# A change to a kernel

A Trainium2 kernel in Tile. Each change is traced through the code before it is run; then its result is given, and at the end why.

## The inputs

The reference program's inputs, by name, type and shape:

~~~text
x: float32 [625, 512]
src: int32 [20625]
dst: int32 [20625]
edge_type_4: int32 [20625]
edge_weight: float32 [20625]
L0_gnn_W_self: float32 [512, 512]
L0_gnn_b_self: float32 [512]
L0_gnn_W_rel: float32 [4, 512, 512]
L0_gnn_b_rel: float32 [4, 512]
L0_gnn_ln1_g: float32 [512]
L0_gnn_ln1_b: float32 [512]
L0_gnn_ln2_g: float32 [512]
L0_gnn_ln2_b: float32 [512]
L0_gnn_W_ffn1: float32 [512, 1024]
L0_gnn_b_ffn1: float32 [1024]
L0_gnn_W_ffn2: float32 [1024, 512]
L0_gnn_b_ffn2: float32 [512]
~~~

## The kernel

This version passes the check below. Parts that the changes do not touch are left out, as marked.

~~~python
from contextlib import ExitStack
import math
import concourse.bass as bass
import concourse.tile as tile
from concourse import mybir
from concourse.masks import make_identity
from concourse._compat import with_exitstack
F32 = mybir.dt.float32
F32R = mybir.dt.float32r
I32 = mybir.dt.int32
BF16 = mybir.dt.bfloat16
AF = mybir.ActivationFunctionType
ALU = mybir.AluOpType
P = 128
class EdgePlan:
    def __init__(self, n_nodes, n_tiles, n_free, nb):
        per_node = 1.0 + n_free / n_nodes
        def edge_of(node, sign):
            q = min(node, n_nodes) / n_nodes
            return node * per_node + sign * (4.0 * math.sqrt(n_free * q * (1.0 - q)) + 1.0)
        self.window = []
        for j in range(n_tiles):
            lo = max((n for n in range(n_nodes) if edge_of(n, 1) <= j * P), default=0)
            hi = min((n for n in range(n_nodes) if edge_of(n, -1) > j * P + P - 1), default=n_nodes)
            self.window.append((lo, hi))
        self.s1, self.s8 = round(P / per_node), round(8 * P / per_node)
        starts = [self.s8 * (j // 8) + self.s1 * (j % 8) for j in range(n_tiles)]
        self.base = min(w[0] - s for w, s in zip(self.window, starts))
# ... lines 29 to 34 stand in the diff
    N, D = out.shape
    R = w_rel.shape[0]
    F = w_ffn1.shape[1]
    NT = edges.shape[2]
    NB = -(-N // P)
    NP = NB * P
    KD = D // P
    KF = F // P
    EPS = 1e-5
    ep = EdgePlan(N, NT, n_edges - N, NB)
    plan = ep.blocks
    NC = R * NB
    HOTS = 4
    OUTER = (0, NB - 1)
    tiles_of = {b: [j for j in range(NT) if plan[j] == [b]] for b in OUTER}
    outer = [(b, tiles_of[b][0], len(tiles_of[b])) for b in OUTER]
    def window(b, j):
        return max(ep.window[j][0], b * P), min(ep.window[j][1], (b + 1) * P)
    PE, DVE, ACT = mybir.EngineType.PE, mybir.EngineType.DVE, mybir.EngineType.Activation
    const = ctx.enter_context(tc.tile_pool(name="const", bufs=1))
    work = ctx.enter_context(tc.tile_pool(name="work", bufs=2))
    dram = ctx.enter_context(tc.tile_pool(name="dram", bufs=1, space=bass.MemoryType.DRAM))
    ps = ctx.enter_context(tc.tile_pool(name="ps", bufs=4, space=bass.MemoryType.PSUM))
    ps_acc = ctx.enter_context(tc.tile_pool(name="ps_acc", bufs=3, space=bass.MemoryType.PSUM))
    ps_one = ctx.enter_context(tc.tile_pool(name="ps_one", bufs=1, space=bass.MemoryType.PSUM))
    early_stack = ctx.enter_context(ExitStack())
    early = early_stack.enter_context(tc.tile_pool(name="early", bufs=1))
    xs = const.tile([P, NB, D], F32, name="xs")
# ... lines 63 to 66 left out
    bf1 = const.tile([P, KF], F32, name="bf1")
    w1_sb = const.tile([P, KD, F], F32, name="w1_sb")
    w2_sb = const.tile([P, KF, D], F32, name="w2_sb")
# ... lines 70 to 75 left out
        for k0, k1 in ks:
# ... lines 77 to 80 left out
        nc.sync.dma_start(to, bass.AP(tensor=rows_in.tensor, offset=rows_in.offset + n0,
                                      ap=[[0, P], [1, n1 - n0]]))
# ... lines 83 to 94 left out
    def later_loads(r):
        if r == 0:
            load_wr(2)
            nc.sync.dma_start(ws_sb, w_self.rearrange("(k p) n -> p k n", p=P))
            nc.sync.dma_start(bf1, bf1_in)
# ... lines 100 to 102 left out
        if r == 2:
            nc.sync.dma_start(w2_sb, w_ffn2.rearrange("(k p) n -> p k n", p=P))
    bself_bc, g1_bc, b1_bc, g2_bc, b2_bc, bf2_bc = (
        rows[:, i * D:(i + 1) * D] for i in range(6))
    zeros = const.tile([P, D], BF16, name="zeros")
    nc.vector.memset(zeros, 0.0)
    ident = const.tile([P, P], F32, name="ident")
    make_identity(nc, ident)
    ones = const.tile([P, 1], F32, name="ones")
    nc.vector.memset(ones, 1.0)
    gelu_of = const.tile([P, 1], F32, name="gelu_of")
    half = const.tile([P, 1], F32, name="half")
    nc.vector.memset(half, -0.5)
    rs_col = const.tile([P, 1], F32, name="rs_col")
    nc.vector.memset(rs_col, -8192.0)
    node_row = const.tile([P, NP], F32, name="node_row")
# ... lines 119 to 125 stand in the diff
        mv = work.tile([P, 2], F32, tag="mv", name=f"mv_{name}", bufs=HOTS)
        nc.vector.bn_aggr(mv, st)
        t = work.tile([P, 3], F32, tag="rs", name=f"rs_{name}", bufs=HOTS)
# ... lines 129 to 155 stand in the diff
        rstd = rsqrt_pow(t, False)
        nb_ = work.tile([P, 1], F32, tag="nb", name=f"nb_{i}", bufs=4)
        nc.vector.tensor_scalar(nb_, mean, rstd, -1.0, op0=ALU.mult, op1=ALU.mult)
        for c in (slice(0, D // 2), slice(D // 2, D)) if i == 0 else (slice(0, D),):
            nc.scalar.activation(z[:, i, c], xs[:, i, c], AF.Relu, bias=nb_, scale=rstd)
    table = dram.tile([R * NP, D], F32, name="table")
    KEPT = 5
    kept = {}
    def table_rows(r, i, between=None):
        p = ps.tile([P, D], F32, tag="ps", name=f"pt_{r}_{i}")
        for k in range(KD):
            if k == KD // 2 and between:
                between()
            nc.tensor.matmul(p, hT[:, k, i * P:(i + 1) * P], wr_sb[r][:, k, :],
                             start=(k == 0), stop=(k == KD - 1))
        c = r * NB + i
        if c >= NC - KEPT:
            m = kept[c] = const.tile([P, D], F32, name=f"m_{c}")
        else:
            m = early.tile([P, D], F32, tag="msg", name=f"m_{c}", bufs=3)
        nc.vector.tensor_add(m, p, brel_bc[:, r * D:(r + 1) * D])
        row0 = r * NP + i * P
        nc.sync.dma_start(table[row0:row0 + P, :], m)
    def self_part(i):
        p = []
        def half_of(k0):
            if k0 == 0:
                p.append(ps.tile([P, D], F32, tag="ps", name=f"pz_{i}"))
# ... lines 184 to 193 stand in the diff
    wgt = ed[:, 3, :].bitcast(F32)
    row_i = const.tile([P, NT], I32, name="row_i")
    n_out = const.tile([1, 1], I32, name="n_out")
    lim = early.tile([P, 4, NT], F32, name="lim")
    limits = []
    for j in range(NT):
        b0, b1 = plan[j][0], plan[j][-1]
        limits.append(window(b0, j) if b0 == b1 and b0 in OUTER else (b0 * P, (b1 + 1) * P))
    def set_limits(a):
        j0 = 0
        for j in range(1, NT + 1):
            if j == NT or limits[j][a] != limits[j0][a]:
                nc.gpsimd.memset(lim[:, a, j0:j], float(limits[j0][a]))
                j0 = j
    def edge_columns():
        nc.vector.scalar_tensor_tensor(row_i, typ_f, float(NP), src_f, op0=ALU.mult, op1=ALU.add)
    def count_outside():
        nc.vector.tensor_tensor(lim[:, 0, :], dst_f, lim[:, 0, :], op=ALU.is_lt)
        nc.vector.tensor_tensor(lim[:, 1, :], dst_f, lim[:, 1, :], op=ALU.is_ge)
        nc.vector.tensor_scalar(lim[:, 3, :], lim[:, 2, :], float(ep.width), None, op0=ALU.is_ge)
        nc.vector.tensor_scalar(lim[:, 2, :], lim[:, 2, :], 0.0, None, op0=ALU.is_lt)
        cnt = const.tile([P, 1], F32, name="cnt")
        nc.vector.reduce_sum(cnt, lim.rearrange("p a t -> p (a t)"), axis=mybir.AxisListType.X)
        def total():
            pcnt = ps.tile([P, D], F32, tag="ps", name="pcnt")
            nc.tensor.matmul(pcnt[0:1, 0:1], cnt, ones, start=True, stop=True)
            nc.vector.tensor_copy(n_out, pcnt[0:1, 0:1])
        return total
    NE = sum(n for _, _, n in outer)
    GW = D // NC
    outer_tiles = [(b, j) for b, j0, n in outer for j in range(j0, j0 + n)]
    bank_of = []
    for b, j in outer_tiles:
        lo, hi = window(b, j)
# ... lines 228 to 232 left out
    key = early.tile([P, 3, NE], F32, name="key")
    sums_w = {}
# ... lines 235 to 238 left out
    def outer_columns():
# ... lines 240 to 242 left out
        for b, j0, n in outer:
            to, at = slice(k, k + n), slice(j0, j0 + n)
# ... lines 245 to 253 left out
        for _, j0, n in outer:
            to, at = slice(k, k + n), slice(j0, j0 + n)
# ... lines 256 to 261 left out
    def empty_bank(k):
        b, n0, n1 = bank_of[k]
        p, t = bank[-1], early.tile([P, D], F32, tag="sum", name=f"sum_{b}_{n0}", bufs=3)
        if b not in sums_w:
            sums_w[b] = const.tile([P, NC, P], F32, name=f"sums_w{b}")
# ... lines 267 to 279 left out
        end = bank_of[k + 1][1] if k + 1 < NE and bank_of[k + 1][0] == b else n1
# ... lines 281 to 285 left out
    def outer_hots(k0, n):
        oh = early.tile([P, 2, P], F32, tag="os", name=f"os_{k0}", bufs=2)
# ... lines 288 to 291 left out
        for k in range(k0, k0 + n):
            b, j = outer_tiles[k]
            lo, hi = window(b, j)
            if first_of_bank(k):
                hi = bank_of[k][2]
            for part in range(2):
                nc.scalar.activation(ohw[:, k - k0, part, :], oh[:, k - k0, :], AF.Copy,
                                     scale=w2[:, part, k:k + 1].bitcast(F32))
            ow = early.tile([P, GW * NC], F32R, tag="od", name=f"od_{k}", bufs=OD)
# ... lines 301 to 304 left out
    def outer_sums(k0, n, ohw, ows):
        for k, ow in zip(range(k0, k0 + n), ows):
            _, n0, n1 = bank_of[k]
            lo, hi = window(*outer_tiles[k])
            last = k + 1 == NE or first_of_bank(k + 1)
            if first_of_bank(k):
                bank.append(ps_acc.tile([P, D], F32, tag="acc", name=f"bank_{k}"))
            for part in range(2):
                start = part == 0 and first_of_bank(k)
                end = n1 if start else hi
# ... lines 315 to 318 left out
    rdeg = const.tile([P, NB], F32, name="rdeg")
    W = ep.width
# ... lines 321 to 323 left out
    dst_mod = const.tile([P, NT], F32, name="dst_mod")
# ... lines 325 to 340 left out
    def degree_hots(j0, nj, rel, row_w, w3):
        oc = work.tile([P, nj, W], BF16, tag="oc", name=f"oc_{j0}", bufs=HOTS)
        nc.vector.tensor_tensor(oc, rel[:, j0:j0 + nj].unsqueeze(2).to_broadcast([P, nj, W]),
                                row_w.unsqueeze(1).to_broadcast([P, nj, W]), op=ALU.is_equal)
        return j0, nj, oc, w3
    pdeg = {}
    def degree_sums(j0, nj, oc, w3):
        for j in range(j0, j0 + nj):
            s = ep.starts[j]
            lo, hi = max(s, 0), min(s + W, NP)
            for q in range(lo // D, (hi - 1) // D + 1):
                a, z_ = max(lo, q * D), min(hi, (q + 1) * D)
                if q not in pdeg:
                    pool, tag = (ps_one, "one") if q == 0 else (ps, "ps")
                    pdeg[q] = pool.tile([P, D], F32, tag=tag, name=f"pdeg_{q}")
                    nc.tensor.matmul(pdeg[q][:3, :], zeros[:, :3], zeros, start=True, stop=False)
                last = j == NT - 1 or ep.starts[j + 1] >= (q + 1) * D
                nc.tensor.matmul(pdeg[q][:3, a - q * D:z_ - q * D], w3[:, j, :], oc[:, j - j0, a - s:z_ - s],
                                 start=False, stop=last)
    dg = const.tile([3, NP], F32, name="dg")
    def degree_end():
        for q, p in pdeg.items():
            n = min(D, NP - q * D)
            nc.vector.tensor_copy(dg[:, q * D:q * D + n], p[:3, :n])
        def spread_rows():
            pr = ps.tile([P, D], F32, tag="ps", name="pr")
            for b in range(NB):
                nc.tensor.matmul(pr[:, b:b + 1], dg[:, b * P:(b + 1) * P], ones[:3, :], start=True, stop=True)
# ... lines 369 to 445 stand in the diff
        nc.sync.dma_start(out[b * P:b * P + whole, c], o[:whole, c])
# ... lines 447 to 457 stand in the diff
    for _, _, n in outer:
        groups += [(k + a, min(2, n - a)) for a in range(0, n, 2)]
        k += n
    with tc.manual_schedule(engines={PE, DVE, ACT, mybir.EngineType.Pool}):
        stats = variance(xs[:, 0, :], "x0")
        def next_norm(i):
            nonlocal stats
            if i < NB:
                pre_norm(i, *stats)
            if i + 1 < NB:
                stats = variance(xs[:, i + 1, :], f"x{i + 1}")
        warm = ps_one.tile([P, D], F32, tag="one", name="warm")
        for _ in range(WARM):
            nc.tensor.matmul(warm, zeros[:, :P], zeros, start=True, stop=True)
        next_norm(0)
        hots, hots_1, made = [], [], 0
# ... lines 474 to 477 left out
        for r in range(R):
            for i in range(NB):
# ... lines 480 to 482 left out
                table_rows(r, i, next_transposed if r == 0 and i + 1 < NB else None)
# ... lines 484 to 487 left out
                for _ in range(2):
                    if (r, i) >= (0, 2) and groups:
                        hots_1.append(outer_hots(*groups.pop(0)))
                if (r, i) == (0, NB - 1):
                    set_limits(1)
                if (r, i) == (1, 0):
                    nc.scalar.activation(gelu_of, ones, AF.Gelu)
                if (r, i) == (2, 0):
                    edge_columns()
                    cols = degree_columns()
                if r == 3:
                    nc.vector.tensor_add(z[:, i, :], z[:, i, :], bself_bc)
                    nc.vector.tensor_add(xs[:, i, :], xs[:, i, :], b2_bc)
                if (r, i) == (3, 0):
                    for g_bc in (g1_bc, g2_bc):
                        nc.vector.tensor_scalar(g_bc, g_bc, 1.0 / RS, None, op0=ALU.mult)
                if hots and (r, i) > (2, 2):
                    degree_sums(*hots.pop(0))
                if r >= 2 and i > 0 and made < len(chunks):
                    hots.append(degree_hots(*chunks[made], *cols))
                    made += 1
                if (r, i) == (2, NB - 1):
                    total_outside = count_outside()
            later_loads(r)
        for made_ in hots_1:
            outer_sums(*made_)
        for made_ in hots:
            degree_sums(*made_)
# ... lines 516 to 664 stand in the diff
        nc.vector.memset(z, 0.0)
        with tc.For_i(0, NT, 1) as j:
            gi = const.tile([P, 1], I32, name="gi")
            nc.vector.tensor_copy(gi, row_i[:, bass.ds(j, 1)])
# ... lines 669 to 675 stand in the diff
            go = const.tile([P, NP], F32, tag="T", name="go")
            nc.vector.tensor_scalar(go, node_row, gw[:, 0:1], gw[:, 1:2],
                                    op0=ALU.is_equal, op1=ALU.mult)
            pd = ps.tile([P, D], F32, tag="ps", name="pd")
            for b in range(NB):
                pg = ps_one.tile([P, D], F32, tag="one", name=f"pg{b}")
                nc.tensor.matmul(pg[:NG], go[:, b * NG:(b + 1) * NG], gm, start=True, stop=True)
                nc.vector.tensor_add(z[:NG, b, :], z[:NG, b, :], pg[:NG])
                nc.tensor.matmul(pd[:NG, b:b + 1], go[:, b * NG:(b + 1) * NG], ones, start=True, stop=True)
            nc.vector.tensor_add(dg[:NG], dg[:NG], pd[:NG, :NB])
        nc.vector.tensor_scalar(dg, dg, 1.0, None, op0=ALU.max)
        nc.vector.reciprocal(dg, dg)
        with tc.For_i(0, NB, 1) as b:
            zb = edge.tile([P, D], F32, tag="ms", name="zb", bufs=MS)
            nc.sync.dma_start(zb, z_kept[bass.ds(b * NG, P), :])
            xb = edge.tile([P, D], F32, tag="ms", name="xb", bufs=MS)
            nc.sync.dma_start(xb, x[bass.ds(b * NG, P), :])
            nc.vector.tensor_add(xb, xb, b2_bc)
            rd = work.tile([P, 1], F32, tag="rd", name="rd")
            nc.vector.tensor_copy(rd, dg[:, bass.ds(b, 1)])
# ... lines 696 to 710 stand in the diff
_OUTS = [((625, 512), "float32")]
def kernel(**inputs):
    import numpy as _np
    import concourse.bacc as _bacc
    from concourse.bass_utils import run_bass_kernel_spmd as _run
    nc = _bacc.Bacc("TRN2", target_bir_lowering=False, num_devices=1)
    a = {k: _np.ascontiguousarray(v) for k, v in inputs.items()}
    n_nodes = a["x"].shape[0]
    n_edges = a["src"].shape[0]
    nt = -(-n_edges // P)
    def tiled(v, fill):
        v = _np.concatenate([v, _np.full(nt * P - n_edges, fill, v.dtype)])
        return v.reshape(nt, P).T
    edges = _np.ascontiguousarray(_np.stack([
        tiled(a["src"], 0), tiled(a["dst"], n_nodes - 1), tiled(a["edge_type_4"], 0),
        tiled(a["edge_weight"], 0).view(_np.int32)], axis=1))
    x = _np.concatenate([a["x"], _np.zeros((-n_nodes % P, a["x"].shape[1]), a["x"].dtype)])
    rows = _np.concatenate([a[k].reshape(-1) for k in _ROWS])[None]
    bf1 = _np.ascontiguousarray(a["L0_gnn_b_ffn1"].reshape(-1, P).T)
    arrays, args = {}, []
    for name, v in [("x", x), ("edges", edges), *((k, a[k]) for k in _WS), ("rows", rows), ("bf1", bf1)]:
        arrays[f"in_{name}_dram"] = v
        args.append(nc.dram_tensor(f"in_{name}_dram", v.shape, mybir.dt.from_np(v.dtype), kind="ExternalInput").ap())
    for i, (shape, dtype) in enumerate(_OUTS):
        dt = mybir.dt.from_np(_np.dtype(dtype))
        args.append(nc.dram_tensor(f"out_{i}_dram", shape, dt, kind="ExternalOutput").ap())
# ... lines 737 to 740 left out
~~~

## The check

Each version is built for the chip and then run in the instruction-level simulator with its race detector on. The run must end, and the outputs must be finite and agree with the reference within bounds. A version can fail by a data race, a semaphore race, a deadlock, NaN or inf, wrong values, a read of memory that it has not written, or a refusal by the build. The simulator fills memory that was never written with NaN and refuses most reads of bytes that still belong to an earlier tile. Tile gives a tile its slot at its first write; tiles of one tag take their slots in the order in which the code first writes them, while other ready work may be reordered; a deadlock over slots is found when the kernel is built.

## Change 1, to the kernel above

~~~diff
--- before.py
+++ after.py
@@ -29,6 +29,62 @@
         self.width = max(w[1] - s for w, s in zip(self.window, starts)) - self.base
         self.starts = [s + self.base for s in starts]
         self.blocks = [[b for b in range(nb) if lo < (b + 1) * P and hi > b * P] for lo, hi in self.window]
+class Plan:
+    class Op:
+        pass
+    def __init__(self, buffers):
+        self.buffers, self.ops = dict(buffers), []
+    def op(self, engine, us, fn, after=(), take=(), give=(), lag=0.08, rank=None, order=False):
+        o = Plan.Op()
+        o.engine, o.us, o.fn, o.take, o.give, o.lag, o.rank = engine, us, fn, list(take), list(give), lag, rank
+        if engine == "PE":
+            o.lag = max(lag, 0.25)
+        o.after = [(a, a.us if order and a.engine == engine else a.us + (0.0 if a.engine == engine == "PE" else a.lag))
+                   for a in after if a is not None]
+        o.n, o.at, o.nexts = len(self.ops), None, []
+        for a, _ in o.after:
+            a.nexts.append(o)
+        self.ops.append(o)
+        return o
+    def emit(self):
+        for o in reversed(self.ops):
+            o.tail = o.us + o.lag + max((b.tail for b in o.nexts), default=0.0)
+        order = self.times()
+        for o in order:
+            if o.fn:
+                o.fn()
+    def times(self):
+        left, order, t = list(self.ops), [], 0.0
+        free, buffers, back = {"POOL": 3.8}, dict(self.buffers), []
+        key = lambda o: (o.rank if o.rank else (4, -o.tail), o.n)
+        while left:
+            for e in [e for e in back if e[0] <= t + 1e-6]:
+                back.remove(e)
+                buffers[e[1]] += 1
+            can = {}
+            for o in left:
+                if free.get(o.engine, 0.0) > t + 1e-6 or any(buffers[k] < o.take.count(k) for k in o.take):
+                    continue
+                if any(a.at is None or a.at + d > t + 1e-6 for a, d in o.after):
+                    continue
+                if o.engine not in can or key(o) < key(can[o.engine]):
+                    can[o.engine] = o
+            for o in can.values():
+                if any(buffers[k] < o.take.count(k) for k in o.take):
+                    continue
+                o.at = t
+                for k in o.take:
+                    buffers[k] -= 1
+                back += [(t + o.us + o.lag, k) for k in o.give]
+                free[o.engine] = t + o.us
+                left.remove(o)
+                order.append(o)
+            if not can:
+                times = [e[0] for e in back] + list(free.values())
+                times += [max(a.at + d for a, d in o.after) for o in left
+                          if o.after and all(a.at is not None for a, _ in o.after)]
+                t = min(x for x in times if x > t + 1e-6)
+        return order
 @with_exitstack
 def gnn_layer(ctx, tc, x, edges, w_self, w_rel, w_ffn1, w_ffn2, rows_in, bf1_in, out, n_edges):
     nc = tc.nc
@@ -119,7 +175,7 @@
     nc.gpsimd.iota(node_row, pattern=[[1, NP]], base=0, channel_multiplier=0,
                    allow_small_or_imprecise_dtypes=True)
     def variance(in_, name):
-        st = work.tile([P, 6], F32, tag="bn", name=f"st_{name}")
+        st = work.tile([P, 6], F32, tag="bn", name=f"st_{name}", bufs=HOTS)
         nc.vector.bn_stats(st, in_)
         return aggregate(st, name)
     def aggregate(st, name):
@@ -129,27 +185,20 @@
         nc.vector.tensor_scalar(t[:, 0:1], mv[:, 1:2], EPS, None, op0=ALU.add)
         return mv[:, 0:1], t
     RS = -8192.0
-    def rsqrt_scaled(t):
-        v, y, a = (t[:, j:j + 1] for j in range(3))
-        nc.vector.tensor_scalar(y.bitcast(I32), v.bitcast(I32), 1, None, op0=ALU.logical_shift_right)
-        nc.vector.tensor_scalar(y.bitcast(I32), y.bitcast(I32), -1.0, float(0x5F3759DF),
-                                op0=ALU.mult, op1=ALU.add)
-        for three in (3.0, 12.0, 768.0):
-            nc.vector.scalar_tensor_tensor(a, y, v, y, op0=ALU.mult, op1=ALU.mult)
-            nc.vector.scalar_tensor_tensor(y, a, three, y, op0=ALU.subtract, op1=ALU.mult)
-        return y
     def rsqrt_pow(t, scale):
         v, y = t[:, 0:1], t[:, 1:2]
         nc.gpsimd.tensor_tensor(y, v, half, op=ALU.pow)
         if scale:
             nc.gpsimd.tensor_tensor(y, y, rs_col, op=ALU.mult)
         return y
-    def transposed(dest, in_, i, name):
-        n = dest.shape[1]
+    def turn(in_, name, n=KD):
         p = ps.tile([P, KD, P], F32, tag="ps", name=f"tp_{name}")
         for k in range(n):
             nc.tensor.transpose(p[:, k, :], in_[:, k * P:(k + 1) * P], ident)
-        nc.scalar.copy(dest[:, :, i * P:(i + 1) * P], p[:, :n, :])
+        return p
+    def transposed(dest, in_, i, name):
+        n = dest.shape[1]
+        nc.scalar.copy(dest[:, :, i * P:(i + 1) * P], turn(in_, name, n)[:, :n, :])
     z = const.tile([P, NB, D], F32, name="z")
     hT = const.tile([P, KD, NP], F32, tag="T", name="hT")
     def pre_norm(i, mean, t):
@@ -184,10 +233,10 @@
             for k in range(k0, k0 + KD // 2):
                 nc.tensor.matmul(p[0], hT[:, k, i * P:(i + 1) * P], ws_sb[:, k, :],
                                  start=(k == 0), stop=(k == KD - 1))
-            if k0 > 0:
-                nc.vector.tensor_add(z[:, i, :], p[0], z[:, i, :])
-                nc.sync.dma_start(z_kept[i * P:(i + 1) * P, :], z[:, i, :])
-        return [lambda k0=k0: half_of(k0) for k0 in range(0, KD, KD // 2)]
+        def done():
+            nc.vector.tensor_add(z[:, i, :], p[0], z[:, i, :])
+            nc.sync.dma_start(z_kept[i * P:(i + 1) * P, :], z[:, i, :])
+        return (lambda: half_of(0)), (lambda: half_of(KD // 2)), done
     z_kept = dram.tile([NP, D], F32, name="z_kept")
     fl = const.tile([P, 3, NT], F32, name="fl")
     src_f, dst_f, typ_f = fl[:, 0, :], fl[:, 1, :], fl[:, 2, :]
@@ -369,77 +418,101 @@
             nc.vector.tensor_scalar(rdeg, pr[:, :NB], 1.0, None, op0=ALU.max)
             nc.vector.reciprocal(rdeg, rdeg)
         return spread_rows
-    def outer_products():
-        order = list(range(NC - KEPT, NC)) + list(range(NC - KEPT))
-        def load(i):
-            if i < NC:
-                kept[order[i]] = edge.tile([P, D], F32, tag="tr", name=f"tr_{i}", bufs=LA)
-                nc.sync.dma_start(kept[order[i]], table[order[i] * P:(order[i] + 1) * P, :])
-        def step(i):
-            if i == 0:
-                for i_ in range(LA):
-                    load(KEPT + i_)
-            for b in OUTER:
-                if i == 0:
-                    pool, tag = (ps_acc, "acc") if b == 0 else (ps_one, "one")
-                    acc[b,] = pool.tile([P, D], F32, tag=tag, name=f"acc{b}")
-                nc.tensor.matmul(acc[b,], sums_w[b][:, order[i], :], kept[order[i]],
-                                 start=(i == 0), stop=(i == NC - 1))
-            if i >= KEPT:
-                load(i + LA)
-        return [(1.72, 0.0, lambda i=i: step(i)) for i in range(NC)]
-    def first_norm(zi, name, pool_pow=False):
-        mean, t = variance(zi, f"z{name}")
-        a = work.tile([P, D], F32, tag="ow", name=f"za_{name}", bufs=HOTS)
-        nc.vector.scalar_tensor_tensor(a, zi, mean, g1_bc, op0=ALU.subtract, op1=ALU.mult)
-        rstd = rsqrt_pow(t, True) if pool_pow else rsqrt_scaled(t)
-        x1 = work.tile([P, D], F32, tag="ow", name=f"x1_{name}", bufs=HOTS)
-        nc.vector.scalar_tensor_tensor(x1, a, rstd, b1_bc, op0=ALU.mult, op1=ALU.add)
-        nc.vector.tensor_add(zi, x1, bf2_bc)
-        return x1
-    def feed_forward(x1T_b, gT, members, name, halves=False):
+    def rsqrt_steps(box, first):
+        def col(j):
+            return box["t"][:, j:j + 1]
+        def guess():
+            v, y = col(0), col(1)
+            nc.vector.tensor_scalar(y.bitcast(I32), v.bitcast(I32), 1, None, op0=ALU.logical_shift_right)
+            nc.vector.tensor_scalar(y.bitcast(I32), y.bitcast(I32), -1.0, float(0x5F3759DF),
+                                    op0=ALU.mult, op1=ALU.add)
+        def improve(three):
+            v, y, a = col(0), col(1), col(2)
+            nc.vector.scalar_tensor_tensor(a, y, v, y, op0=ALU.mult, op1=ALU.mult)
+            nc.vector.scalar_tensor_tensor(y, a, three, y, op0=ALU.subtract, op1=ALU.mult)
+        return [("r0", "DVE", 0.36, guess, [first])] + [
+            (f"r{i + 1}", "DVE", 0.40, lambda three=three: improve(three), [f"r{i}"])
+            for i, three in enumerate((3.0, 12.0, 768.0))]
+    def first_norm(zi, name, got, pool_pow=False):
+        def stats_():
+            got["st"] = work.tile([P, 6], F32, tag="bn", name=f"st_z{name}", bufs=HOTS)
+            nc.vector.bn_stats(got["st"], zi)
+        def mean_():
+            got["mean"], got["t"] = aggregate(got["st"], f"z{name}")
+        def centred():
+            got["a"] = edge.tile([P, D], F32, tag="ow", name=f"za_{name}", bufs=OW)
+            nc.vector.scalar_tensor_tensor(got["a"], zi, got["mean"], g1_bc, op0=ALU.subtract, op1=ALU.mult)
+        def scaled():
+            got["x1"] = edge.tile([P, D], F32, tag="ow", name=f"x1_{name}", bufs=OW)
+            nc.vector.scalar_tensor_tensor(got["x1"], got["a"], got["t"][:, 1:2], b1_bc, op0=ALU.mult, op1=ALU.add)
+        def bias():
+            nc.vector.tensor_add(zi, got["x1"], bf2_bc)
+        rs = [("r3", "POOL", 1.2, lambda: rsqrt_pow(got["t"], True), ["mean"])] if pool_pow else \
+            rsqrt_steps(got, "mean")
+        return [("st", "DVE", 0.68, stats_, []), ("mean", "DVE", 0.36, mean_, ["st"])] + rs + [
+            ("a", "DVE", 0.70, centred, ["mean"]), ("x1", "DVE", 0.72, scaled, ["a", "r3"]),
+            ("bias", "DVE", 0.66, bias, ["x1"])]
+    def feed_forward(x1T_b, box, members, name, halves=False):
         H = 5 * D // 8
         nn = members[-1][0].stop
+        pus = {}
         def up(f):
-            pu = ps.tile([P, D], F32, tag="ps", name=f"pu_{name}_{f}")
+            pu = pus[f] = ps.tile([P, D], F32, tag="ps", name=f"pu_{name}_{f}")
             for k in range(KD):
                 nc.tensor.matmul(pu[:, :nn], w1_sb[:, k, f * P:(f + 1) * P], x1T_b[:, k, :nn],
                                  start=(k == 0), stop=(k == KD - 1))
-            nc.scalar.activation(gT[:, f, :nn], pu[:, :nn], AF.Gelu, bias=bf1[:, f:f + 1])
+        def act(f):
+            nc.scalar.activation(box["gT"][:, f, :nn], pus[f][:, :nn], AF.Gelu, bias=bf1[:, f:f + 1])
         def down(i):
             at, zi, xi, store = members[i]
             n = at.stop - at.start
             cols = [slice(0, H), slice(H, D)] if halves else [slice(0, D)]
-            st = []
+            po, got = {}, {}
             def part(h, f0, f1):
                 c = cols[h]
                 w = c.stop - c.start
                 if f0 == 0:
-                    st.append(ps.tile([P, D], F32, tag="ps", name=f"po_{name}_{i}_{h}"))
-                po = st[-1]
+                    po[h] = ps.tile([P, D], F32, tag="ps", name=f"po_{name}_{i}_{h}")
                 for f in range(f0, f1):
-                    nc.tensor.matmul(po[:n, :w], gT[:, f, at], w2_sb[:, f, c], start=(f == 0), stop=(f == KF - 1))
-                if f1 < KF:
-                    return
+                    nc.tensor.matmul(po[h][:n, :w], box["gT"][:, f, at], w2_sb[:, f, c],
+                                     start=(f == 0), stop=(f == KF - 1))
+            def summed(h):
+                c = cols[h]
                 if h == 0:
-                    st[:] = [work.tile([P, D], F32, tag="ow", name=f"y_{name}_{i}", bufs=HOTS),
-                             work.tile([P, 2, 6], F32, tag="bn", name=f"st_y{name}_{i}"), po]
+                    got["y"] = edge.tile([P, D], F32, tag="ow", name=f"y_{name}_{i}", bufs=OW)
+                    got["st"] = work.tile([P, 2, 6], F32, tag="bn", name=f"st_y{name}_{i}", bufs=HOTS)
                     if n < P:
-                        nc.vector.tensor_copy(st[0], zi)
-                y, bn = st[:2]
-                nc.vector.tensor_add(y[:n, c], po[:n, :w], zi[:n, c])
-                nc.vector.bn_stats(bn[:, h, :], y[:, c])
-                if h == len(cols) - 1:
-                    mean, t = aggregate(bn[:, :len(cols), :], f"y{name}_{i}")
-                    a = work.tile([P, D], F32, tag="ow", name=f"ya_{name}_{i}", bufs=HOTS)
-                    nc.vector.scalar_tensor_tensor(a, y, mean, g2_bc, op0=ALU.subtract, op1=ALU.mult)
-                    rstd = rsqrt_scaled(t)
-                    for c in cols:
-                        nc.vector.scalar_tensor_tensor(y[:, c], a[:, c], rstd, xi[:, c], op0=ALU.mult, op1=ALU.add)
-                        store(y, c)
+                        nc.vector.tensor_copy(got["y"], zi)
+                nc.vector.tensor_add(got["y"][:n, c], po[h][:n, :c.stop - c.start], zi[:n, c])
+            def stats_(h):
+                nc.vector.bn_stats(got["st"][:, h, :], got["y"][:, cols[h]])
+            def mean_():
+                got["mean"], got["t"] = aggregate(got["st"][:, :len(cols), :], f"y{name}_{i}")
+            def centred():
+                got["a"] = edge.tile([P, D], F32, tag="ow", name=f"ya_{name}_{i}", bufs=OW)
+                nc.vector.scalar_tensor_tensor(got["a"], got["y"], got["mean"], g2_bc,
+                                               op0=ALU.subtract, op1=ALU.mult)
+            def scaled():
+                for c in cols:
+                    nc.vector.scalar_tensor_tensor(got["y"][:, c], got["a"][:, c], got["t"][:, 1:2], xi[:, c],
+                                                   op0=ALU.mult, op1=ALU.add)
+                    store(got["y"], c)
             n_f = 2 * len(cols)
-            return [lambda h=h, f=f: part(h, f, f + n_f) for h in range(len(cols)) for f in range(0, KF, n_f)]
-        return [lambda f=f: up(f) for f in range(KF)], [d for i in range(len(members)) for d in down(i)]
+            parts = [(h, f, f + n_f, n_f * 0.87 * (cols[h].stop - cols[h].start) / D, lambda h=h, f=f: part(h, f, f + n_f))
+                     for h in range(len(cols)) for f in range(0, KF, n_f)]
+            norm = []
+            for h in range(len(cols)):
+                w = (cols[h].stop - cols[h].start) / D
+                norm.append((f"y{h}", "DVE", 0.66 * w + (0.5 if n < P else 0.0), lambda h=h: summed(h),
+                             [f"po{h}", "z"] + ([f"y{h - 1}"] if h else [])))
+                norm.append((f"st{h}", "DVE", 0.70 * w, lambda h=h: stats_(h), [f"y{h}"]))
+            norm.append(("mean", "DVE", 0.36, mean_, [f"st{h}" for h in range(len(cols))]))
+            norm += rsqrt_steps(got, "mean")
+            norm.append(("a", "DVE", 0.70, centred, ["mean"]))
+            norm.append(("scaled", "DVE", 0.72, scaled, ["a", "r3"]))
+            norm.append(("stored", "SP", 0.0, None, ["scaled"]))
+            return parts, norm
+        return [(lambda f=f: up(f), lambda f=f: act(f)) for f in range(KF)], [down(i) for i in range(len(members))]
     def store_block(b, o, c):
         n = min(P, N - b * P)
         whole = n if n == P else n // 16 * 16
@@ -447,11 +520,16 @@
         if whole < n:
             nc.scalar.dma_start(out[b * P + whole:N, c], o[whole:n, c])
     DG = 27
-    MS = 6
+    MS = 7
     OD = 7
     OH = 4
     WARM = 13
-    HL = 5
+    HL = 6
+    LO = 5
+    OHS = 4
+    OW = 6
+    GT = 1
+    GATHER = 1.33
     LA = 3
     chunks = [(j0, min(DG, NT - j0)) for j0 in range(0, NT, DG)]
     groups, k = [], 0
@@ -516,149 +594,159 @@
         spread_rows = degree_end()
     early_stack.close()
     edge = ctx.enter_context(tc.tile_pool(name="edge", bufs=3))
-    with tc.manual_schedule(engines={PE}):
-        x1T = const.tile([P, KD, NP], F32, tag="T", name="x1T")
-        gT = edge.tile([P, KF, 2 * P], F32, tag="gT", name="gT", bufs=1)
-        of_sum = {}
-        for j in range(NT):
-            if len(plan[j]) > 1 or plan[j][0] not in OUTER:
-                of_sum.setdefault(tuple(plan[j]), []).append(j)
-        order_of = sorted(of_sum, key=lambda bs: (not set(bs) & set(OUTER), -bs[0] if set(bs) & set(OUTER) else bs))
-        gathered = [j for bs in order_of for j in of_sum[bs]]
-        pending = {b: {(b,)} | {bs for bs in of_sum if b in bs} for b in range(NB)}
-        inner = [b for b in range(NB) if b not in OUTER]
-        together = [OUTER] + [[b] for b in inner]
-        place = {b: i for i, b in enumerate(b for bs in together for b in bs)}
-        acc, ohs = {}, {}
-        G = 4
-        def edge_tile(j):
-            ms = edge.tile([P, D], F32, tag="ms", name=f"ms_{j}", bufs=MS)
-            nc.gpsimd.indirect_dma_start(
-                out=ms, out_offset=None, in_=table[:, :],
-                in_offset=bass.IndirectOffsetOnAxis(ap=row_i[:, j:j + 1], axis=0))
-            w = wgt[:, j:j + 1]
-            hi = edge.tile([P, D], F32R, tag="hi", name=f"hi_{j}", bufs=HL)
-            nc.scalar.activation(hi, ms, AF.Copy, scale=w)
-            lo = edge.tile([P, D], F32R, tag="lo", name=f"lo_{j}", bufs=HL - 1)
-            nc.vector.scalar_tensor_tensor(lo, ms, w, hi.bitcast(F32), op0=ALU.mult, op1=ALU.subtract)
-            complete = []
-            bs = tuple(plan[j])
-            tiles = of_sum[bs]
-            at = j - tiles[0]
-            first, end = at == 0, j == tiles[-1]
-            if first:
-                acc[bs] = ps_acc.tile([P, D], F32, tag="acc", name=f"acc{bs[0]}_{len(bs)}")
-            if at % G == 0:
-                ng = min(G, tiles[-1] - j + 1)
-                ohs[bs] = edge.tile([P, G, P], F32R, tag="oh", name=f"oh_{j}", bufs=4)
-                d, row = (dst_f, node_row[:, bs[0] * P:(bs[0] + 1) * P]) if len(bs) == 1 else (dst_mod, node_row[:, :P])
-                nc.vector.tensor_tensor(
-                    ohs[bs][:, :ng, :], d[:, j:j + ng].unsqueeze(2).to_broadcast([P, ng, P]),
-                    row.unsqueeze(1).to_broadcast([P, ng, P]), op=ALU.is_equal)
-            oh = ohs[bs][:, at % G, :]
-            nc.tensor.matmul(acc[bs], oh, hi, start=first, stop=False)
-            nc.tensor.matmul(acc[bs], oh, lo, start=False, stop=end)
-            if end:
-                complete.append(bs)
-            return complete
-        FIRST, PACE, NORM = 10.0, 1.33, 5.0
-        now = 0.0
-        ready = FIRST
-        steps = []
-        number = [0]
-        def offer(rank, earliest, work_):
-            if work_:
-                number[0] += 1
-                steps.append((rank, number[0], earliest, work_))
-        def run(item):
-            nonlocal now
-            rank, _, _, work_ = item
-            steps.remove(item)
-            us, wait, step = work_[0]
-            step()
-            now += us
-            offer(rank, now + wait, work_[1:])
-        def add_sums(bs):
-            assert selves >= set(bs) and "spread" in ends
-            if len(bs) == 2:
-                H = P // 2
-                for b, rows_ in ((bs[0], slice(H, P)), (bs[1], slice(0, H))):
-                    nc.vector.scalar_tensor_tensor(z[rows_, b, :], acc[bs][rows_, :], rdeg[rows_, b:b + 1],
-                                                   z[rows_, b, :], op0=ALU.mult, op1=ALU.add)
-            else:
-                b = bs[0]
-                nc.vector.scalar_tensor_tensor(z[:, b, :], acc[bs], rdeg[:, b:b + 1], z[:, b, :],
-                                               op0=ALU.mult, op1=ALU.add)
-            for b in bs:
-                pending[b].remove(bs)
-                if not pending[b]:
-                    norm_and_feed(b)
-        def norm_and_feed(b):
-            nonlocal ready
-            last = b == inner[-1]
-            assert b in selves
-            x1 = first_norm(z[:, b, :], b, pool_pow=last)
-            ready = max(ready, now + NORM)
-            def turned():
-                transposed(x1T, x1, place[b], f"x1_{b}")
-                blocks = next(bs for bs in together if b in bs)
-                normed.add(b)
-                if set(blocks) <= normed:
-                    feed(blocks, last)
-            normed_at[0] = max(normed_at[0], now) + 5.5
-            offer(9, normed_at[0] + 3.5, [(0.7, 0.0, turned)])
-        to_feed = []
-        normed_at = [0.0]
-        normed = set()
-        def feed(blocks, last):
-            members, n = [], 0
-            for b in blocks:
-                nb_ = min(P, N - b * P)
-                members.append((slice(n, n + nb_), z[:, b, :], xs[:, b, :], lambda o, c, b=b: store_block(b, o, c)))
-                n += nb_
-            at = place[blocks[0]] * P
-            ups, downs = feed_forward(x1T[:, :, at:at + len(blocks) * P], gT, members, blocks[0], halves=last)
-            work_ = [(0.9 * len(blocks), 1.0 if st is ups[-1] else 0.0, st) for st in ups]
-            work_ += [(1.72, 0.0, st) for st in downs]
-            work_.append((0.0, 0.0, feed_next))
-            to_feed.append(work_)
-            if len(to_feed) == 1:
-                offer(10, now + 1.9, work_)
-        def feed_next():
-            to_feed.pop(0)
-            if to_feed:
-                offer(10, now, to_feed[0])
-        selves = set()
-        def self_steps(i):
-            first, second = self_part(i)
-            return [(1.72, 0.0, first), (1.72, 0.0, lambda: (second(), selves.add(i)))]
-        selfs = {i: self_steps(i) for i in range(NB)}
-        ends = {}
-        products = outer_products()
-        def read_outside():
-            ends["outside"] = nc.values_load(n_out[0:1, 0:1], min_val=0, max_val=2 * P * NT)
-        chain = products[:3] + selfs[inner[1]] + [(0.2, 0.0, total_outside)] + products[3:7]
-        chain += [(0.1, 0.0, read_outside)] + products[7:]
+    x1T = const.tile([P, KD, NP], F32, tag="T", name="x1T")
+    of_sum = {}
+    for j in range(NT):
+        if len(plan[j]) > 1 or plan[j][0] not in OUTER:
+            of_sum.setdefault(tuple(plan[j]), []).append(j)
+    order_of = sorted(of_sum, key=lambda bs: (not set(bs) & set(OUTER), -bs[0] if set(bs) & set(OUTER) else bs))
+    inner = [b for b in range(NB) if b not in OUTER]
+    together = [OUTER] + [[b] for b in inner]
+    place = {b: i for i, b in enumerate(b for bs in together for b in bs)}
+    G = 4
+    todo = Plan(dict(ms=MS, hi=HL, lo=LO, oh=OHS, tr=LA, ps=4, acc=3, one=1, ow=2 * OW, gT=2 * GT))
+    op = todo.op
+    at_ = {}
+    turned_down = op("PE", 0.3, lambda: at_.update(spread=spread_rows()), rank=(2, 0.5), take=["ps"])
+    spread = op("DVE", 0.5, None, after=[turned_down], give=["ps"], rank=(0.6,))
+    def read_outside():
+        at_["outside"] = nc.values_load(n_out[0:1, 0:1], min_val=0, max_val=2 * P * NT)
+    own = {}
+    for n, b in enumerate((OUTER[1], inner[-1], inner[0], OUTER[0], inner[1])):
+        first, second, done = self_part(b)
+        rank = (2, n if n < 4 else 4.5)
+        s = op("PE", 1.74, first, take=["ps"], rank=rank)
+        s = op("PE", 1.74, second, after=[s], lag=0.25, rank=rank)
+        own[b] = op("DVE", 0.68, done, after=[s], give=["ps"], rank=(0.6,))
+    acc = {}
+    adds = {b: [] for b in range(NB)}
+    def gather(j, ms):
+        ms[j] = edge.tile([P, D], F32, tag="ms", name=f"ms_{j}", bufs=MS)
+        nc.gpsimd.indirect_dma_start(
+            out=ms[j], out_offset=None, in_=table[:, :],
+            in_offset=bass.IndirectOffsetOnAxis(ap=row_i[:, j:j + 1], axis=0))
+    def high(j, ms, hi):
+        hi[j] = edge.tile([P, D], F32R, tag="hi", name=f"hi_{j}", bufs=HL)
+        nc.scalar.activation(hi[j], ms[j], AF.Copy, scale=wgt[:, j:j + 1])
+    def low(j, ms, hi, lo):
+        lo[j] = edge.tile([P, D], F32R, tag="lo", name=f"lo_{j}", bufs=LO)
+        nc.vector.scalar_tensor_tensor(lo[j], ms[j], wgt[:, j:j + 1], hi[j].bitcast(F32),
+                                       op0=ALU.mult, op1=ALU.subtract)
+    def edge_hots(bs, j, ng, ohs):
+        ohs[0] = edge.tile([P, G, P], F32R, tag="oh", name=f"oh_{j}", bufs=OHS)
+        d, row = (dst_f, node_row[:, bs[0] * P:(bs[0] + 1) * P]) if len(bs) == 1 else (dst_mod, node_row[:, :P])
+        nc.vector.tensor_tensor(
+            ohs[0][:, :ng, :], d[:, j:j + ng].unsqueeze(2).to_broadcast([P, ng, P]),
+            row.unsqueeze(1).to_broadcast([P, ng, P]), op=ALU.is_equal)
+    def edge_sum(bs, j, k, ohs, hi, lo):
+        tiles = of_sum[bs]
+        if j == tiles[0]:
+            acc[bs] = ps_acc.tile([P, D], F32, tag="acc", name=f"acc{bs[0]}_{len(bs)}")
+        nc.tensor.matmul(acc[bs], ohs[0][:, k, :], hi[j], start=(j == tiles[0]), stop=False)
+        nc.tensor.matmul(acc[bs], ohs[0][:, k, :], lo[j], start=False, stop=(j == tiles[-1]))
+    def add_to(b, of, rows_):
+        nc.vector.scalar_tensor_tensor(z[rows_, b, :], of()[rows_, :], rdeg[rows_, b:b + 1], z[rows_, b, :],
+                                       op0=ALU.mult, op1=ALU.add)
+    H = P // 2
+    ms, hi, lo = {}, {}, {}
+    g_last, n = None, 0
+    for bs in order_of:
+        tiles = of_sum[bs]
+        m = None
+        for k, j in enumerate(tiles):
+            rank = (0, n)
+            if k % G == 0:
+                ng, ohs = min(G, len(tiles) - k), [None]
+                hots_op = op("DVE", 0.17 * ng + 0.03, lambda bs=bs, j=j, ng=ng, ohs=ohs: edge_hots(bs, j, ng, ohs),
+                             take=["oh"], rank=(0.5, n))
+            g_last = op("POOL", GATHER, lambda j=j: gather(j, ms), after=[g_last], take=["ms"], lag=2.4, order=True,
+                        rank=rank)
+            h = op("ACT", 0.69, lambda j=j: high(j, ms, hi), after=[g_last], take=["hi"], rank=rank)
+            l = op("DVE", 0.70, lambda j=j: low(j, ms, hi, lo), after=[h], take=["lo"], give=["ms"], rank=rank)
+            end = j == tiles[-1]
+            m = op("PE", 0.47, lambda bs=bs, j=j, k=k, ohs=ohs: edge_sum(bs, j, k % G, ohs, hi, lo),
+                   after=[h, l, hots_op, m], take=["acc"] if k == 0 else [],
+                   give=["hi", "lo"] + (["oh"] if end or k % G == G - 1 else []), lag=0.25, rank=rank)
+            n += 1
+        for q, b in enumerate(bs):
+            half_ = slice(0, P) if len(bs) == 1 else slice(H, P) if q == 0 else slice(0, H)
+            m = op("DVE", 0.72, lambda b=b, bs=bs, half_=half_: add_to(b, lambda: acc[bs], half_),
+                   after=[m, spread, own[b]], give=["acc"] if b == bs[-1] else [], rank=(1, n))
+            adds[b].append(m)
+    chunk_at = list(range(NC - KEPT, NC)) + list(range(NC - KEPT))
+    def chunk_load(i):
+        kept[chunk_at[i]] = edge.tile([P, D], F32, tag="tr", name=f"tr_{i}", bufs=LA)
+        nc.sync.dma_start(kept[chunk_at[i]], table[chunk_at[i] * P:(chunk_at[i] + 1) * P, :])
+    def chunk_sum(i):
         for b in OUTER:
-            chain.append((0.0, 0.0, lambda b=b: add_sums((b,))))
-        first = selfs[OUTER[1]] + selfs[inner[-1]]
-        chain = first[:2] + [(0.2, 0.0, lambda: ends.update(spread=spread_rows()))] + first[2:] + \
-            selfs[inner[0]] + selfs[OUTER[0]] + chain
-        offer(1, 0.0, chain)
-        left = list(gathered)
-        while left or steps:
-            if left and ready <= now:
-                for bs in edge_tile(left.pop(0)):
-                    add_sums(bs)
-                now += 0.5
-                ready += PACE
-                continue
-            can = [it for it in steps if it[2] <= now]
-            if can:
-                run(min(can))
-            else:
-                now = min([it[2] for it in steps] + ([ready] if left else []))
-    with tc.If(ends["outside"] > 0):
+            if i == 0:
+                pool, tag = (ps_acc, "acc") if b == OUTER[0] else (ps_one, "one")
+                acc[b,] = pool.tile([P, D], F32, tag=tag, name=f"acc{b}")
+            nc.tensor.matmul(acc[b,], sums_w[b][:, chunk_at[i], :], kept[chunk_at[i]],
+                             start=(i == 0), stop=(i == NC - 1))
+    m = ld = None
+    for i in range(NC):
+        if i >= KEPT:
+            ld = op("SP", 0.3, lambda i=i: chunk_load(i), after=[ld], take=["tr"], lag=3.0, order=True, rank=(0, i))
+        m = op("PE", 1.74, lambda i=i: chunk_sum(i), after=[m, ld], take=["acc", "one"] if i == 0 else [],
+               give=["tr"] if i >= KEPT else [], lag=0.25, rank=(2, 4 + 0.01 * i if i < 3 else 5 + 0.01 * i))
+        if i == 6:
+            c = op("PE", 0.1, lambda: total_outside(), after=[m], take=["ps"], give=["ps"], lag=2.0, rank=(2, 5.065))
+        if i == 10:
+            op("PE", 0.1, read_outside, after=[c, m], rank=(2, 5.105))
+    for b in OUTER:
+        adds[b].append(op("DVE", 0.72, lambda b=b: add_to(b, lambda: acc[b,], slice(0, P)),
+                          after=[m, spread, own[b]], give=["acc" if b == OUTER[0] else "one"], rank=(1, n)))
+    turned = {}
+    sums_done = {}
+    for b in range(NB):
+        got, dep = {}, adds[b]
+        steps = first_norm(z[:, b, :], b, got, pool_pow=(b == inner[-1]))
+        made = {}
+        for name, eng, us, fn, needs in steps:
+            made[name] = op(eng, us, fn, after=[made[a] for a in needs] if needs else dep,
+                            take=["ow"] * (2 if name in ("a", "x1") else 0),
+                            give=["ow"] * {"x1": 2, "bias": 1}.get(name, 0), rank=None)
+        p = [None]
+        t = op("PE", 0.46, lambda got=got, p=p, b=b: p.__setitem__(0, turn(got["x1"], f"x1_{b}")),
+               after=[made["x1"]], take=["ps"], give=["ow"], rank=(3,))
+        turned[b] = op("ACT", 0.62, lambda p=p, b=b: nc.scalar.copy(x1T[:, :, place[b] * P:(place[b] + 1) * P], p[0]),
+                       after=[t], give=["ps"], rank=None)
+        sums_done[b] = made["bias"]
+    d_last = None
+    for blocks in together:
+        members, n = [], 0
+        last = blocks == together[-1]
+        for b in blocks:
+            nb_ = min(P, N - b * P)
+            members.append((slice(n, n + nb_), z[:, b, :], xs[:, b, :], lambda o, c, b=b: store_block(b, o, c)))
+            n += nb_
+        at = place[blocks[0]] * P
+        box = {}
+        def new_gT(box=box, name=blocks[0]):
+            box["gT"] = edge.tile([P, KF, 2 * P], F32, tag="gT", name=f"gT_{name}", bufs=GT)
+        ups, downs = feed_forward(x1T[:, :, at:at + len(blocks) * P], box, members, blocks[0], halves=last)
+        gel = []
+        for f, (up, act) in enumerate(ups):
+            d_last = op("PE", 1.66 if len(blocks) > 1 else 0.91,
+                        (lambda up=up, new_gT=new_gT: (new_gT(), up())) if f == 0 else up,
+                        after=[turned[b] for b in blocks] + [d_last], take=["ps"] + (["gT"] * 2 if f == 0 else []),
+                        rank=None)
+            gel.append(op("ACT", 0.46 if len(blocks) > 1 else 0.37, act, after=[d_last], give=["ps"], rank=None))
+        for i, (parts, norm) in enumerate(downs):
+            made, d = {}, None
+            for h, f0, f1, us, fn in parts:
+                d = op("PE", us, fn, after=gel[f0:f1] + [d], take=["ps"] if f0 == 0 else [],
+                       give=["gT"] * (2 // len(downs)) if f1 == KF and h == parts[-1][0] else [], rank=None)
+                made[f"po{h}"] = d
+            made["z"] = sums_done[blocks[i]]
+            for name, eng, us, fn, needs in norm:
+                made[name] = op(eng, us, fn, after=[made[a] for a in needs],
+                                take=["ow"] * (2 if name in ("y0", "a") else 0),
+                                give=["ps"] if name[0] == "y" else ["ow"] * 4 if name == "stored" else [], rank=None)
+    with tc.manual_schedule(engines={PE, DVE, ACT, mybir.EngineType.Pool, mybir.EngineType.SP}):
+        todo.emit()
+    with tc.If(at_["outside"] > 0):
         NG = N // NB
         dg = const.tile([P, NB], F32, name="dg_all")
         nc.vector.memset(dg, 0.0)
@@ -669,7 +757,7 @@
             gw = const.tile([P, 2], F32, name="gw")
             nc.vector.tensor_copy(gw[:, 0:1], dst_f[:, bass.ds(j, 1)])
             nc.vector.tensor_copy(gw[:, 1:2], wgt[:, bass.ds(j, 1)])
-            gm = work.tile([P, D], F32, tag="ow", name="gm", bufs=HOTS)
+            gm = edge.tile([P, D], F32, tag="ow", name="gm", bufs=OW)
             nc.gpsimd.indirect_dma_start(
                 out=gm, out_offset=None, in_=table[:, :],
                 in_offset=bass.IndirectOffsetOnAxis(ap=gi[:, 0:1], axis=0))
@@ -696,15 +784,24 @@
             ext = edge.tile([P, D], F32, tag="ms", name="ext", bufs=MS)
             nc.vector.tensor_copy(ext, z[:, bass.ds(b, 1), :].rearrange("p b d -> p (b d)"))
             nc.vector.scalar_tensor_tensor(zb, ext, rd, zb, op0=ALU.mult, op1=ALU.add)
-            x1 = first_norm(zb, "again")
+            got = {}
+            for _, _, _, step, _ in first_norm(zb, "again", got):
+                step()
             x1T = const.tile([P, KD, NP], F32, tag="T", name="x1T_again")
-            transposed(x1T, x1, 0, "x1_again")
-            gT = edge.tile([P, KF, 2 * P], F32, tag="gT", name="gT_again", bufs=1)
+            transposed(x1T, got["x1"], 0, "x1_again")
+            box = {"gT": edge.tile([P, KF, 2 * P], F32, tag="gT", name="gT_again", bufs=GT)}
             ups, downs = feed_forward(
-                x1T[:, :, :P], gT,
+                x1T[:, :, :P], box,
                 [(slice(0, P), zb, xb, lambda o, c: nc.sync.dma_start(out[bass.ds(b * NG, NG), :], o[:NG]))], "again")
-            for step in ups + downs:
-                step()
+            for up, act in ups:
+                up()
+                act()
+            for parts, norm in downs:
+                for *_, step in parts:
+                    step()
+                for _, _, _, step, _ in norm:
+                    if step:
+                        step()
 _WS = ["L0_gnn_W_self", "L0_gnn_W_rel", "L0_gnn_W_ffn1", "L0_gnn_W_ffn2"]
 _ROWS = ["L0_gnn_b_rel", "L0_gnn_b_self", "L0_gnn_ln1_g", "L0_gnn_ln1_b", "L0_gnn_ln2_g",
          "L0_gnn_ln2_b", "L0_gnn_b_ffn2"]
~~~

### Trace

1. The hunks in diff order:
- `class Plan`: a build-time list scheduler. It calls closures and touches no memory itself.
- `variance`: tag "bn" gets `bufs=HOTS` (4).
- `rsqrt_scaled` goes. `turn` is split from `transposed`, with the same "ps" tile.
- `self_part` returns two PE halves plus `done` (z add, z_kept store).
- `outer_products` goes. `first_norm` and `feed_forward` become named steps. Tag "ow" moves from `work` (4) to `edge` (6).
- Constants: MS 6→7, HL 5→6, lo 4→5. oh stays 4, tr 3, gT 1.
- The edge phase becomes ops in `todo`, emitted under manual order for PE, DVE, ACT, Pool and SP.
- The overflow branch calls the new step lists.

2. Does emission order respect dependencies? In `times`, an op needs `a.at` set for every `after`, and `emit` walks `order`. Every named producer therefore precedes its consumer in program order. `give` returns a count only at `t + o.us + o.lag`, after its op is in `order`. A cross-engine wait then points backward, and a cycle can arise from an access or slot the plan does not model. The remaining steps look for those.

3. Edge tiles. The gather takes "ms" and `low` gives it. `high` also reads ms, but `l` has `after=[h]`, so both readers precede the give. "hi" is taken by `h` and given by `m`; "lo" runs from `l` to `m`. Counts 7/6/5 equal `bufs=MS/HL/LO`. At k=0 `ohs` is a fresh list and k=0..3 use columns 0..3. k=3, or the tile with `end`, gives "oh". k=4 makes another list, and the lambdas bind `ohs=ohs, k=k`. A short last group uses `ng=min(G,len-k)`, and `edge_sum` reads no column past it. `m` starts at None per `bs`, then chains, so `start=True` on tiles[0] is first and `stop` last. Closed.

4. PSUM. "acc" has 3 slots: k==0 takes one, and the add of `bs[-1]` gives it. Does the other half-add come earlier? The second add has `after=[m, ...]`, where `m` is the first add, so yes. Chunk 0 takes one "acc" and the only "one", and the two outer adds return them. `warm` and `pdeg_0` used "one" earlier, and `degree_end` reads pdeg before this phase. "ps" (4): own halves, released by `done`; `spread_rows`, released by `spread`; `turn`, released by the ACT copy; `up`, released by `act`; part f0==0, released by y0 or y1 (`name[0] == "y"` matches no other name). `total_outside` takes and gives at once, with its DVE reader emitted inside the closure. Two live tiles have separate banks. Closed.

5. An unmodelled slot: `x1T` has tag "T" in const, bufs 1, shared with `hT`. Its first write is the ACT copy after `turn`, and it needs every hT read finished. No edge joins `turned[b]` to all of `own`. Could the copy for b=1 be emitted before self part 2, whose rank is (2, 4.5)? That could close a PE/ACT cycle.

6. NB=5 (625 nodes), so own covers 4,3,1,0,2. The first half has no `after` and takes one "ps". `turn` has rank (3,) and also takes one "ps". Whenever `turn` is eligible, an unemitted first half is eligible too, and (2, 4.5) sorts below (3,). The second half takes nothing, and its delay is `a.us + 0.0`, exactly when PE becomes free; rank 2 again beats 3. Thus all hT matmuls precede the first `turn`, regardless of tile counts. The suspicion closes on `rank=(3,)`.

7. "ow" counts two units per tile, 12 in total. `a` takes 2, `x1` takes 2 and returns a's 2; `bias` and `turn` each return one of x1's, its last two readers. For y: y0 takes 2, `a` takes 2, and `stored` returns 4 after `scaled` emitted the stores. Six simultaneous holders each wanting a second tile would stop the planner. That requires six norms half open; at most ten exist. First norms of inner blocks come as sums complete, while outputs follow serial FFNs through the one gT. Six at once looks remote.

8. "mv", "rs" and "bn" have 4 slots, untracked. mv lives from `mean` to `a`, rs to `x1` or `scaled`. A fifth open norm on DVE before the first one's reader would be a cycle. A norm's DVE work is about 4 us; one block's down is 8 × 0.87 = 7 us if KF is 8. Blocks 0 and 4 may open together beside one inner first norm: about three. This is not proven, since tile counts depend on NT, but no printed line forces five.

9. gT: f==0 takes 2 and calls `new_gT`; act writes `box["gT"]`. OUTER has two downs giving 1 each, the others one down giving 2, at `f1 == KF and h == parts[-1][0]`. Thus the next group's first gelu follows every read. Parts wait on `gel[f0:f1]` and chain on d. OUTER's ups come first through `d_last`, and nothing in chunks or outer sums depends on inner ups. No cycle.

10. z: own add, then adds; `st` waits for all of `adds[b]`, including the appended outer one. `bias` writes z after `a` read it, and y0 waits on `made["z"]`. rdeg is written in `spread_rows`, before adds through `spread`. The result column is `got["t"][:, 1:2]`, the y of both rsqrt forms, with scale RS in each, so values match. For block 4, n=113: y is filled from zi before the 113-row add, so all 128 rows have data.

11. SP queue: z_kept stores, chunk loads and outputs in emission order. chunk_load(5) to (7) fill three "tr" slots; load 8 waits for chunk 5's matmul, which gives "tr". `table` reads follow its earlier writers, and Tile supplies the semaphores. The loaded register `outside` follows `total_outside` by `after=[c, m]` and is used only after emit.

12. Late-bound names: `ms, hi, lo` keep their dictionaries until emit. `got`, `p`, `box`, `bs` and `b` are defaults. The overflow branch runs steps in list order, skips the None of "stored", and fills gT before parts. Pool's pow then mult use the same [P,1] partitions, so no Q7 core reads another's output.

13. Space: edge gains ms 2 KiB, hi 2, lo 2 and ow 12, while work loses 8: about 10 KiB per partition net. Several const tiles are in omitted lines, so the total cannot be formed. The Trainium skill's SBUF page leaves about 208 KiB usable, and the large weights make this a real residual risk.

14. Weighing: nothing certain was found. The residual risks are space, then more than four open norms (deadlock). The riskiest access, the copy into x1T over hT's slot, closes by rank order on `rank=(3,)` against `(2, 4.5)`. The forecast is that it passes.

Verdict before the run: it passes the check (chance of passing: 79 in 100).

### Result

The version passed the check.

## Why change 1 passed

A near version deadlocked:

~~~text
DeadlockException: Deadlock detected!
Tile gT_1_2707 (needed by I-2719, InstActivation from kernel.py::465) is waiting for a slot of tag 'gT' of pool 'edge' (bufs=1); all of that tag's slots are held by gT_0_2315.
Tile pu_1_3_2729 (needed by I-2730, InstMatmult from kernel.py::462) is waiting for a slot of tag 'ps' of pool 'ps' (bufs=4); all of that tag's slots are held by po_0_0_0_2598, pu_1_0_2708, pu_1_1_2713, pu_1_2_2721.
If the tiles on a line above must be live at the same time, raise bufs= for their tag or give some of them another tag.
  line 833, in kernel: with tile.TileContext(nc) as tc:
~~~

From that version to this one:

~~~diff
--- before.py
+++ after.py
@@ -529,4 +529,5 @@
     OHS = 4
     OW = 6
+    GT = 1
     GATHER = 1.33
     LA = 3
@@ -604,5 +605,5 @@
     place = {b: i for i, b in enumerate(b for bs in together for b in bs)}
     G = 4
-    todo = Plan(dict(ms=MS, hi=HL, lo=LO, oh=OHS, tr=LA, ps=4, acc=3, one=1, ow=2 * OW, gT=1))
+    todo = Plan(dict(ms=MS, hi=HL, lo=LO, oh=OHS, tr=LA, ps=4, acc=3, one=1, ow=2 * OW, gT=2 * GT))
     op = todo.op
     at_ = {}
@@ -724,5 +725,5 @@
         box = {}
         def new_gT(box=box, name=blocks[0]):
-            box["gT"] = edge.tile([P, KF, 2 * P], F32, tag="gT", name=f"gT_{name}", bufs=1)
+            box["gT"] = edge.tile([P, KF, 2 * P], F32, tag="gT", name=f"gT_{name}", bufs=GT)
         ups, downs = feed_forward(x1T[:, :, at:at + len(blocks) * P], box, members, blocks[0], halves=last)
         gel = []
@@ -730,5 +731,5 @@
             d_last = op("PE", 1.66 if len(blocks) > 1 else 0.91,
                         (lambda up=up, new_gT=new_gT: (new_gT(), up())) if f == 0 else up,
-                        after=[turned[b] for b in blocks] + [d_last], take=["ps"] + (["gT"] if f == 0 else []),
+                        after=[turned[b] for b in blocks] + [d_last], take=["ps"] + (["gT"] * 2 if f == 0 else []),
                         rank=None)
             gel.append(op("ACT", 0.46 if len(blocks) > 1 else 0.37, act, after=[d_last], give=["ps"], rank=None))
@@ -737,5 +738,5 @@
             for h, f0, f1, us, fn in parts:
                 d = op("PE", us, fn, after=gel[f0:f1] + [d], take=["ps"] if f0 == 0 else [],
-                       give=["gT"] if i == len(downs) - 1 and f1 == KF and h == parts[-1][0] else [], rank=None)
+                       give=["gT"] * (2 // len(downs)) if f1 == KF and h == parts[-1][0] else [], rank=None)
                 made[f"po{h}"] = d
             made["z"] = sums_done[blocks[i]]
@@ -789,5 +790,5 @@
             x1T = const.tile([P, KD, NP], F32, tag="T", name="x1T_again")
             transposed(x1T, got["x1"], 0, "x1_again")
-            box = {"gT": edge.tile([P, KF, 2 * P], F32, tag="gT", name="gT_again", bufs=1)}
+            box = {"gT": edge.tile([P, KF, 2 * P], F32, tag="gT", name="gT_again", bufs=GT)}
             ups, downs = feed_forward(
                 x1T[:, :, :P], box,
~~~

The weakest place is the single gT slot shared by the OUTER pair. Each member's `down` starts its own chain at `made, d = {}, None`, so nothing orders member 0 against member 1. In the near version `i == len(downs) - 1` alone gave "gT" back, so the planner counted the slot free once member 1 ended.

The message shows this. `gT_0_2315` still holds the slot and `po_0_0_0_2598` (group 0, member 0) still holds a "ps" slot, yet the ups of group 1 are already in order. I-2719 on ACT waits for gT_1. `pu_1_0` to `pu_1_2` and `po_0_0_0` fill all four "ps" slots, so `pu_1_3` blocks PE. The remaining matmuls of member 0, which alone could free gT_0, likely stand behind it; the message does not print that queue.

The deciding rule comes from the code and the message: a counted buffer may return only after its last reader is emitted. Here `take` is `["gT"] * 2` and each last part gives `2 // len(downs)`. For OUTER that is 1 + 1, for a single block 2. The next first up needs both units, so it follows both chains, with gT still at one slot.

On a chip. No chip run of this version is shown, and a pass in the simulator leaves that open.

The trace in hindsight. The forecast was right. Step 9 decided it: two downs give 1 each, one gives 2, so gT_0's reads come before the next group. Step 8 is false at "A norm's DVE work is about 4 us": a first norm without Pool sums to 4.68 (0.68, 0.36, 0.36, 1.20, 0.70, 0.72, 0.66), a full second norm to 4.70. Its "about three" open norms, its KF of 8 and step 7's "looks remote" were guesses. The result settles both doubts for this build, and the space doubt that step 13 left because of left-out lines. The trace did not ask what happens when member 1's chain ends before member 0's.

To carry over. When a build-time plan counts tile slots by take and give, list every chain that reads the tile and check that the full count returns only after all of them, above all when those chains are not ordered with each other.
